# A change to a kernel

A Trainium2 kernel in raw Bass. Each change is traced through the code before it is run; then its result is given, and at the end why.

## The reference

~~~python
import numpy as np
import jax
import jax.numpy as jnp
def _softmax(x, axis=-1):
    return jax.nn.softmax(x, axis=axis)
def _gelu(x):
    return jax.nn.gelu(x, approximate=True)
def _silu(x):
    return jax.nn.silu(x)
def _sigmoid(x):
    return jax.nn.sigmoid(x)
def _layernorm(x, axis=-1, eps=1e-5):
    m = jnp.mean(x, axis=axis, keepdims=True)
    v = jnp.var(x, axis=axis, keepdims=True)
    return (x - m) / jnp.sqrt(v + eps)
def _scatter_add(tgt, idx, src, axis=0):
    return tgt.at[idx].add(src)
def _segment_sum(src, seg, n):
    return jax.ops.segment_sum(src, seg, n)
kernel_name = 'mk_adj_resnorm_d2_adj_64_948a06'
def setup_inputs(seed: int = 0):
    np.random.seed(seed)
    _w = jnp.asarray
    def _rec_inputs():
        import jax
        import jax.numpy as jnp
        _gk = jax.random.key(seed)
        x = -0.006082 + 1.001 * jax.random.normal(jax.random.fold_in(_gk, 1), (128, 128, 64), jnp.float32)
        _w = (1.0 + jnp.arange(128, dtype=jnp.float32)) ** -0.5
        _w = _w / _w.mean()
        _pij = jnp.clip(0.0625 * _w[:, None] * _w[None, :], 0.0, 1.0)
        _a = jax.random.uniform(jax.random.fold_in(_gk, 2), (128, 128, 128)) < _pij
        _a = jnp.logical_or(_a, jnp.swapaxes(_a, -1, -2))
        _a = jnp.logical_or(_a, jnp.eye(128, dtype=bool))
        _af = _a.astype(jnp.float32)
        _af = _af * jax.random.uniform(jax.random.fold_in(_gk, 3), (128, 128, 128), jnp.float32, 0.05, 4.42607)
        adj = _af
        return x, adj
    x, adj = _rec_inputs()
    def _L0_gnn_setup():
        import jax, jax.numpy as jnp
        import numpy as np
        key = jax.random.key(seed)
        ks = jax.random.split(key, 6)
        B, N, F, H, O = (2, 512, 64, 192, 64)
        x = jax.random.normal(ks[0], (B, N, F), dtype=jnp.float32)
        adj = jax.random.normal(ks[1], (B, N, N), dtype=jnp.float32)
        W1 = jax.random.normal(ks[2], (2 * F, H), dtype=jnp.float32) * (1.0 / np.sqrt(2 * F))
        b1 = jax.random.normal(ks[3], (H,), dtype=jnp.float32) * 0.02
        W2 = jax.random.normal(ks[4], (H, O), dtype=jnp.float32) * (1.0 / np.sqrt(H))
        b2 = jax.random.normal(ks[5], (O,), dtype=jnp.float32) * 0.02
        return {'x': x, 'adj': adj, 'W1': W1, 'b1': b1, 'W2': W2, 'b2': b2}
    _L0_gnn_all = _L0_gnn_setup()
    _L0_gnn_in = {k: v for k, v in _L0_gnn_all.items() if k in ('W1', 'b1', 'W2', 'b2', )}
    del _L0_gnn_all
    def _L1_gnn_setup():
        import jax, jax.numpy as jnp
        import numpy as np
        B, N, H = (4, 4096, 64)
        key = jax.random.key(seed)
        ks = jax.random.split(key, 12)
        s = 1.0 / np.sqrt(H)
        h = jax.random.normal(ks[0], (B, N, H), dtype=jnp.float32)
        A = jax.random.uniform(ks[1], (B, N, N), dtype=jnp.float32)
        W1 = jax.random.normal(ks[2], (H, H), dtype=jnp.float32) * s
        b1 = jnp.zeros((H,), dtype=jnp.float32)
        W2 = jax.random.normal(ks[3], (H, H), dtype=jnp.float32) * s
        b2 = jnp.zeros((H,), dtype=jnp.float32)
        W_ih = jax.random.normal(ks[4], (3 * H, H), dtype=jnp.float32) * s
        b_ih = jnp.zeros((3 * H,), dtype=jnp.float32)
        W_hh = jax.random.normal(ks[5], (3 * H, H), dtype=jnp.float32) * s
        b_hh = jnp.zeros((3 * H,), dtype=jnp.float32)
        return {'h': h, 'A': A, 'W1': W1, 'b1': b1, 'W2': W2, 'b2': b2, 'W_ih': W_ih, 'b_ih': b_ih, 'W_hh': W_hh, 'b_hh': b_hh}
    _L1_gnn_all = _L1_gnn_setup()
    _L1_gnn_in = {k: v for k, v in _L1_gnn_all.items() if k in ('W1', 'b1', 'W2', 'b2', 'W_ih', 'b_ih', 'W_hh', 'b_hh', )}
    del _L1_gnn_all
    return {
        "x": x,
        "adj": adj,
        "L0_gnn_W1": _L0_gnn_in["W1"],
        "L0_gnn_b1": _L0_gnn_in["b1"],
        "L0_gnn_W2": _L0_gnn_in["W2"],
        "L0_gnn_b2": _L0_gnn_in["b2"],
        "L1_gnn_W1": _L1_gnn_in["W1"],
        "L1_gnn_b1": _L1_gnn_in["b1"],
        "L1_gnn_W2": _L1_gnn_in["W2"],
        "L1_gnn_b2": _L1_gnn_in["b2"],
        "L1_gnn_W_ih": _L1_gnn_in["W_ih"],
        "L1_gnn_b_ih": _L1_gnn_in["b_ih"],
        "L1_gnn_W_hh": _L1_gnn_in["W_hh"],
        "L1_gnn_b_hh": _L1_gnn_in["b_hh"],
    }
def reference(x, adj, L0_gnn_W1, L0_gnn_b1, L0_gnn_W2, L0_gnn_b2, L1_gnn_W1, L1_gnn_b1, L1_gnn_W2, L1_gnn_b2, L1_gnn_W_ih, L1_gnn_b_ih, L1_gnn_W_hh, L1_gnn_b_hh):
    import jax
    import jax.numpy as jnp
    def _L0_gnn_ref(x, adj, W1, b1, W2, b2):
        import jax, jax.numpy as jnp
        import numpy as np
        F = x.shape[-1]
        mask = (adj > 0.0).astype(x.dtype)
        W1a, W1b = (W1[:F], W1[F:])
        xj_proj = x @ W1a
        diff = x[:, :, None, :] - x[:, None, :, :]
        h = jax.nn.relu(xj_proj[:, :, None, :] + diff @ W1b + b1)
        hm = jnp.einsum('bjkh,bjk->bjh', h, mask)
        deg = jnp.sum(mask, axis=-1)
        return hm @ W2 + deg[..., None] * b2
    def _L1_gnn_ref(h, A, W1, b1, W2, b2, W_ih, b_ih, W_hh, b_hh):
        import jax, jax.numpy as jnp
        import numpy as np
        B, N, H = (4, 4096, 64)
        m = jax.nn.relu(jnp.einsum('bnh,hk->bnk', h, W1) + b1)
        m = jax.nn.relu(jnp.einsum('bnh,hk->bnk', m, W2) + b2)
        msg = jax.nn.relu(jnp.einsum('bij,bjh->bih', A, m))
        gi = jnp.einsum('bnh,gh->bng', msg, W_ih) + b_ih
        gh = jnp.einsum('bnh,gh->bng', h, W_hh) + b_hh
        i_r, i_z, i_n = jnp.split(gi, 3, axis=-1)
        h_r, h_z, h_n = jnp.split(gh, 3, axis=-1)
        r = jax.nn.sigmoid(i_r + h_r)
        z = jax.nn.sigmoid(i_z + h_z)
        n = jnp.tanh(i_n + r * h_n)
        return (1.0 - z) * n + z * h
    x = _layernorm(x + _L0_gnn_ref(x, adj, L0_gnn_W1, L0_gnn_b1, L0_gnn_W2, L0_gnn_b2), axis=-1)
    x = _layernorm(x + _L1_gnn_ref(x, adj, L1_gnn_W1, L1_gnn_b1, L1_gnn_W2, L1_gnn_b2, L1_gnn_W_ih, L1_gnn_b_ih, L1_gnn_W_hh, L1_gnn_b_hh), axis=-1)
    return x
_drawn_inputs = setup_inputs
def setup_inputs(seed=0):
    import zlib
    import numpy as np
    out = dict(_drawn_inputs(seed))
    spreads = {'L1_gnn_b1': (0.0, 0.1),
     'L1_gnn_b2': (0.0, 0.1),
     'L1_gnn_b_ih': (0.0, 0.8),
     'L1_gnn_b_hh': (0.0, 0.8)}
    factors = {'L0_gnn_b1': 3.024}
    for name, (base, spread) in spreads.items():
        noise = np.random.default_rng([zlib.crc32(name.encode()), seed]).standard_normal(out[name].shape)
        drawn = base * np.exp(spread * noise) if base else spread * noise
        out[name] = jnp.asarray(drawn.astype(out[name].dtype))
    for name, factor in factors.items():
        out[name] = (out[name] * factor).astype(out[name].dtype)
    return out
~~~

## The kernel

This version passes the check below. Parts that the changes do not touch are left out, as marked.

~~~python
from contextlib import ExitStack
import numpy as np
import concourse.bass as bass
from concourse import mybir
F32 = mybir.dt.float32
BF16 = mybir.dt.bfloat16
I32 = mybir.dt.int32
ALU = mybir.AluOpType
ACT = mybir.ActivationFunctionType
AX = mybir.AxisListType
NB = 128
N = 128
F = 64
H = 192
GB = 8
NG = NB // GB
PG = GB // 2
NP = NB // 2
# ... lines 19 to 23 left out
CI = 0
CTX = CI + 128
# ... lines 26 to 34 left out
NC = CC1 + 64
def constants():
    c = np.zeros((128, NC), np.float32)
    i = np.arange(128)
    c[:, CI:CI + 128] = np.eye(128)
# ... lines 40 to 52 left out
class Queues:
# ... lines 54 to 58 left out
    def put(self, engine, make, waits=(), done=None, n=1):
        token = None
        if done:
            if done not in self.sems:
                self.sems[done] = self.sem(done)
                self.value[done] = 0
            self.value[done] += n
            token = (done, self.value[done])
        self.lists[engine].append((make, [w for w in waits if w], done, n))
        return token
    def run(self, name, engine):
        seen = {}
        for make, waits, done, n in self.lists[name]:
            need = {}
            for s, v in waits:
# ... lines 74 to 78 left out
            last = make(engine)
            if done:
                last.then_inc(self.sems[done], n)
def build(nc, adj, adjt, xt, w1, w1bt, b1, w2, b2, w1g, b1g, w2g, b2g, wih, bih, whh, bhh, cst, out):
    ctx = ExitStack()
    with ctx:
        def sb(name, shape, dt=F32):
            return ctx.enter_context(nc.sbuf_tensor(name, shape, dt))
        q = Queues(lambda name: ctx.enter_context(nc.semaphore(name)))
        T = {}
        def put(*args, **kw):
            return q.put(*args, **kw)
        def tk(name, i):
            return T.get((name, i))
        cs = sb("cs", [128, NC])
# ... lines 94 to 99 left out
        on3 = sb("on3", [128, 128], BF16)
        wuv = sb("wuv", [128, 2 * H + F])
# ... lines 102 to 110 left out
        br = sb("br", [3, H + F], BF16)
# ... lines 112 to 120 left out
        AT = [sb(f"AT{i}", [128, GB, 128]) for i in range(3)]
        XT = [sb(f"XT{i}", [128, PG, 128]) for i in range(3)]
        M8 = sb("M8", [128, GB, 128], BF16)
        RK = sb("RK", [128, GB, 128], BF16)
        Q8 = [sb(f"Q8{i}", [128, GB, 128], BF16) for i in range(2)]
        CM = sb("CM", [128, GB, NTH])
        NV = sb("NV", [128, GB], BF16)
        N12 = [sb(f"N12{i}", [128, GB], BF16) for i in range(2)]
# ... lines 129 to 135 stand in the diff
        SS = sb("SS", [128, 2, 128], BF16)
        SE = sb("SE", [128, 2, 128], BF16)
        OV = sb("OV", [128, 2, 128], BF16)
        OVF = sb("OVF", [128, 2, 128])
        GS = sb("GS", [128, 512], BF16)
        OK = [sb(f"OK{i}", [128, C1, 512], BF16) for i in range(2)]
        OK0 = [sb(f"OKX{i}", [128, C0 - C1, 256], BF16) for i in range(2)]
        OT = [sb(f"OT{i}", [128, 2, 128]) for i in range(2)]
        UV = [sb(f"UV{i}", [128, 2, H]) for i in range(2)]
# ... lines 145 to 147 left out
        S = [sb(f"S{i}", [128, 2, H]) for i in range(2)]
        Z = sb("Z", [128, 2, H])
        MT = [sb(f"MT{i}", [128, 2, 128]) for i in range(3)]
        ST = sb("ST", [128, 512])
        XR = [sb(f"XR{i}", [128, GB, F]) for i in range(2)]
        X1 = sb("X1", [128, GB, F])
        SQ = sb("SQ", [128, GB, F])
        st = sb("st", [128, 4, GB])
        XG = sb("XG", [128, PG, 128])
        M1 = sb("M1", [128, PG, 128])
        M2 = sb("M2", [128, GB, F])
        MS = sb("MS", [128, PG, 128])
        GR = sb("GR", [128, 512])
        GZ = sb("GZ", [128, 512])
        GN = sb("GN", [128, 512])
        GT = sb("GT", [128, 512])
        fb = sb("fb", [128, 1], BF16)
        fi = sb("fi", [1, 1], I32)
# ... lines 166 to 183 stand in the diff
            t_ms = put("gpsimd", lambda e, t=t: e.memset(t, 0.0), (), "ms")
        t_ms = put("gpsimd", lambda e: e.memset(st[:, 3, :], -0.5), (), "ms")
        t_one = put("gpsimd", lambda e: e.memset(on3[:], 1.0), (), "ones")
        t_c = dma(cs[:], cst, "dc")
        for h in range(2):
            dma(wa[64 * h:64 * h + 64, :], w1[0:F, :], "dw")
            dma(wuv[64 * h:64 * h + 64, H + F:2 * H + F], w1[F:2 * F, :], "dw")
# ... lines 191 to 194 left out
        dma(b2r[:], b2.rearrange("(a n) -> a n", a=1).to_broadcast([3, F]), "dw")
        dma(bs[:, 0, 0:H], b1.rearrange("(a n) -> a n", a=1).to_broadcast([3, H]), "dw")
        t_w = dma(bs[:, 1, 0:F], b2g.rearrange("(a n) -> a n", a=1).to_broadcast([3, F]), "dw")
        def load(g):
            T["A8", g] = dma(A8[g % 2][:], adj[:, g * GB:(g + 1) * GB, :], f"dA{g % 2}", [tk("mask", g - 2)])
            T["XT", g] = dma(XT[g % 3][:], xt[:, g * PG:(g + 1) * PG, :], f"dY{g % 3}",
                             [tk("o0", PG * (g - 3) + PG - 1)])
            T["AT", g] = dma(AT[g % 3][:], adjt[:, g * GB:(g + 1) * GB, :], f"dT{g % 3}",
                             [tk("mt", PG * (g - 3) + PG - 1), tk("msg", g - 3)])
        load(0)
        for h in range(2):
            s = slice(64 * h, 64 * h + 64)
# ... lines 207 to 215 left out
        for d, s in ((idb[:], CI), (trx[:], CTX), (tri[:], CTI), (iot[:], CIO)):
            put("vector", lambda e, d=d, s=s: e.tensor_copy(d, cs[:, s:s + 128]), [t_c], "cb")
        put("vector", lambda e: e.tensor_copy(rst[:], cs[:, CRS:CRS + GB * 128]), [], "cb")
        put("vector", lambda e: e.tensor_copy(mlr[:], cs[0:2, CML:CML + 384]), [], "cb")
        put("vector", lambda e: e.tensor_copy(BDC[:, 0:64], cs[:, CC0:CC0 + 64]), [], "cb")
        t_cb = put("vector", lambda e: e.tensor_copy(BDC[:, 64:128], cs[:, CC1:CC1 + 64]), [], "cb")
        t_wu = put("vector", lambda e: e.tensor_tensor(wuv[:, 0:H], wa[:], wuv[:, H + F:2 * H + F], ALU.add), [t_w], "wu")
        t = put("vector", lambda e: e.tensor_reduce(wst[:, 0:2], w2r[:], AX.X, ALU.add), [t_w], "wc")
        t = put("vector", lambda e: e.scalar_tensor_tensor(
            w2c[:], wst[:, 0:2].unsqueeze(2).to_broadcast([128, 2, F]), -1.0 / F, w2r[:], ALU.mult, ALU.add), [t], "wc")
        t_w2 = t
        t = put("vector", lambda e: e.tensor_reduce(wst[0:3, 2:3], b2r[:], AX.X, ALU.add), [], "wc")
        t = put("vector", lambda e: e.scalar_tensor_tensor(
            bs[:, 0, H:H + F], wst[0:3, 2:3].to_broadcast([3, F]), -1.0 / F, b2r[:], ALU.mult, ALU.add), [t, t_ms], "wc")
        w = [t]
        for i in range(3):
            src = bs if i == 0 else be
            t = put("vector", lambda e, i=i, src=src: e.tensor_copy(bp[:, :, i, :], src[:]), w, "bp")
            if i < 2:
                t = put("vector", lambda e, i=i, src=src: e.tensor_tensor(be[:], src[:], bp[:, :, i, :], ALU.subtract),
                        [t], "bp")
            w = [t]
        for i in range(3):
            sel = cs[0:3, CSL + i:CSL + i + 1]
            if i == 0:
                t = put("vector", lambda e, i=i, sel=sel: e.tensor_scalar(be[:], bp[:, :, i, :], sel, None, ALU.mult),
                        [t_c] + w, "bp")
            else:
                t = put("vector", lambda e, i=i, sel=sel: e.scalar_tensor_tensor(
                    be[:], bp[:, :, i, :], sel, be[:], ALU.mult, ALU.add), [t], "bp")
        put("vector", lambda e: e.tensor_copy(br[:], be[:, 0, :]), [t], "bp")
# ... lines 247 to 253 stand in the diff
                e.matmul(PS[s, b, 0:F], wbt[:, 0, :], w2c[:, 0, :], start=True, stop=False)
                last = e.matmul(PS[s, b, 0:F], wbt[:, 1, :], w2c[:, 1, :], start=False, stop=True)
            return last
# ... lines 257 to 263 stand in the diff
                               [T["A8", g], tk("q8", g - 1)], "mask")
            yield
            T["rk", g] = put("vector", lambda e: e.tensor_tensor_scan(
                RK[:].rearrange("p b n -> p (b n)"), rst[:], M8[:].rearrange("p b n -> p (b n)"), 0.0, ALU.mult, ALU.add),
                [T["mask", g], t_cb, tk("nn", g - 1)], "rk")
            yield
            T["q8", g] = put("vector", lambda e: e.tensor_tensor(Q8[i][:], M8[:], RK[:], ALU.mult),
                             [T["rk", g], tk("gp", PG * (g - 2) + PG - 1)], "q8")
            a = put("vector", lambda e: e.tensor_tensor(
                CM[:], RK[:, :, 127:128].to_broadcast([128, GB, NTH]),
                cs[:, CTH:CTH + NTH].unsqueeze(1).to_broadcast([128, GB, NTH]), ALU.is_gt),
                [T["rk", g]], "cm")
            def red(e):
                with nc.allow_low_precision(reason="counts up to 15"):
                    return e.tensor_reduce(NV[:], CM[:], AX.X, ALU.add)
            a = put("vector", red, [a, tk("off", g - 1)], "nv")
# ... lines 280 to 286 stand in the diff
            T["off", g] = put("tensor", off, [a] + w, "off")
            s = slice(g * GB, (g + 1) * GB)
            t = put("vector", lambda e: e.scalar_tensor_tensor(
                NN[:, s], NV[:], -float(C1), RK[:, :, 127], ALU.mult, ALU.add), [], "nn")
# ... lines 291 to 309 stand in the diff
                put("vector", lambda e, a=a, cc=cc: e.tensor_scalar(SS[:, a, :], iot[:], VO[:, cc:cc + 1], None, ALU.is_ge),
# ... lines 311 to 379 stand in the diff
        count = [0]
        def quad(p, t, r, n):
            i, m = p % 2, count[0]
            count[0] += 1
            def gather(e):
                for a in range(2):
# ... lines 386 to 397 stand in the diff
            elif r == 0:
                dst, w = TA[i][t][:], tk(f"close{t}", p - 2)
            else:
                ring[0] += 1
                k = ring[0]
                dst, w = TR[k % 4][:], tk("add", k - 4)
            T[f"mx{t}", p] = T["m", m] = mx = put("vector", lambda e: e.tensor_tensor(dst, src, u, ALU.max),
                                                  [ga, T["uv" if t else "u", p], w], "max")
            if n == 2 and r:
                T["acc", t, p] = T["add", k] = put("gpsimd", lambda e: e.tensor_tensor(
                    TA[i][t][:], TA[i][t][:], dst, ALU.add), [mx, T.get(("acc", t, p))], "add")
        ring = [0]
        def own(p):
            i, g = p % 2, p // PG
            t = put("vector", lambda e: e.tensor_tensor(S[i][:], TA[i][0][:, :, 0, :], TA[i][0][:, :, 1, :], ALU.add),
                    [T["acc", 0, p], tk("st", p - 2)], "s0")
            T["close0", p] = t
            yield
            t = put("vector", lambda e: e.tensor_tensor(S[i][:], S[i][:], TS[i][:], ALU.add), [t, T["mx0", p]], "s0")
            for a in range(2):
                T["s0", p] = put("vector", lambda e, a=a: e.scalar_tensor_tensor(
                    S[i][:, a, :], RU[i][:, a, :], NN[:, 2 * p + a:2 * p + a + 1], S[i][:, a, :], ALU.mult, ALU.add),
                    [t, T["ru", p], T["nn", g]], "s0")
        def tail(p, dense=False):
            g, j, i = p // PG, p % PG, p % 2
            if not dense:
                yield
# ... lines 425 to 469 stand in the diff
            T["sq"] = a = put("vector", lambda e: e.tensor_reduce(st[:, 1, :], SQ[:], AX.X, ALU.add), [a, T.get("rs")], "ln")
            a = put("vector", lambda e: e.tensor_scalar(st[:, 2, :], st[:, 1, :], F * EPS, None, ALU.add), [a], "ln")
            a = put("gpsimd", lambda e: e.tensor_tensor(st[:, 2, :], st[:, 2, :], st[:, 3, :], ALU.pow), [a, t_ms], "pow")
            yield
            yield
            T[done] = T["rs"] = put("vector", lambda e: e.scalar_tensor_tensor(
                dst, src, F ** 0.5, st[:, 2, :].unsqueeze(2).to_broadcast([128, GB, F]), ALU.mult, ALU.mult), [a], "ln")
        def layer1(g, where=None):
# ... lines 478 to 517 stand in the diff
                    last = e.matmul(PS[s, b, 128 * (k // 2):128 * (k // 2) + 128], M2[:, k, :], AT[g % 3][:, k, :],
# ... lines 519 to 554 stand in the diff
            t = put("gpsimd", lambda e: e.tensor_tensor(GT[:], XGf, GN[:], ALU.subtract), [t], "gd")
            t = put("gpsimd", lambda e: e.tensor_tensor(GT[:], GT[:], GZ[:], ALU.mult), [t, t_z], "gd")
# ... lines 557 to 563 stand in the diff
                                    start=True, stop=True)
                return last
            a = put("tensor", yt, [t] + w, "yt")
# ... lines 567 to 573 stand in the diff
            where = slice(g * GB, (g + 1) * GB) if where is None else where
            T["out", g] = dma(out[:, where, :], YO[:], "out", [T["yo", g]])
        def finish(gen):
            for _ in gen:
                pass
        finish(ranks(0))
        finish(prep(0))
        parts = [(0, r, min(2, C0 - r)) for r in range(0, C0, 2)] + [(1, r, 2) for r in range(0, C1, 2)]
        deep = iter(())
        clock = 0
        for p in range(NP):
            g, j = p // PG, p % PG
            nxt = prep(p + 1) if p + 1 < NP else iter(())
            prv = tail(p - 1) if p else iter(())
            if j == 0 and g and g + 1 < NG:
                load(g + 1)
            if j == 0:
                rk = ranks(g + 1) if g + 1 < NG else iter(())
            for n, (t, r, k) in enumerate(parts):
                quad(p, t, r, k)
                next(prv, 0)
                next(nxt, 0)
                if j == 1:
                    next(rk, 0)
                if t and r == 2:
                    mine = own(p)
                if t and r >= 2:
                    next(mine, 0)
                clock += 1
# ... lines 603 to 625 stand in the diff
                def _(e):
                    q.run("tensor", e)
                @block.vector
                def _(e):
                    q.run("vector", e)
                @block.scalar
                def _(e):
                    q.run("scalar", e)
                @block.gpsimd
                def _(e):
                    q.run("gpsimd", e)
                @block.sync
                def _(e):
                    q.run("sync", e)
                    e.wait_ge(q.sems["out"], q.value["out"])
                    if "flag" in q.sems:
                        e.wait_ge(q.sems["flag"], q.value["flag"])
        emit(q)
        over = nc.values_load(fi[:], min_val=0, max_val=128)
        with nc.If(over > 0):
# ... lines 646 to 652 stand in the diff
                T["AT", 0] = dma(AT[0][:], adjt[:, here, :], "dT")
                T["XT", 0] = dma(XT[0][:], xt[:, bass.ds(gv * PG, PG), :], "dY")
                t_mk = put("vector", lambda e: e.tensor_scalar(A8[0][:], A8[0][:], 0.0, None, ALU.is_gt), [T["A8", 0]], "mask")
                m = 0
# ... lines 657 to 667 stand in the diff
                        for r in range(32):
                            def spread(e, a=a, r=r, m=m):
                                for s in range(4):
                                    k = 4 * r + s
                                    last = e.matmul(PS[:, 2 * (m % 2) + s // 2, 256 * (s % 2):256 * (s % 2) + H],
                                                    cs[:, CI + k:CI + k + 1].to_broadcast([128, 128]), E1[:, a, :],
                                                    start=True, stop=True)
                                return last
                            T["ga", p] = ga = put("tensor", spread, [T["u", p], tk("m", m - 2)], "ga")
                            src = PS[:, 2 * (m % 2):2 * (m % 2) + 2, :].rearrange("p b (s n) -> p (b s) n", s=2)[:, :, 0:H]
                            t = TR[0][:].rearrange("p a s n -> p (a s) n")
                            w = T["m", m] = put("vector", lambda e, t=t, src=src, a=a, p=p: e.tensor_tensor(
                                t, src, UA[p % 3][:, a:a + 1, 0:H].to_broadcast([128, 4, H]), ALU.max), [ga, T["u", p], t_z], "max")
                            w = put("vector", lambda e, t=t, a=a, p=p, r=r: e.tensor_tensor(
                                t, t, A8[0][:, 2 * p + a, 4 * r:4 * r + 4].unsqueeze(2).to_broadcast([128, 4, H]), ALU.mult),
                                [w, t_mk], "md")
                            dst = S[i][:, a, :] if r == 0 else TS[0][:, 0, :]
                            w = put("vector", lambda e, t=t, dst=dst: e.tensor_reduce(
                                dst, t.rearrange("p s n -> p n s"), AX.X, ALU.add), [w, tk("st", p - 2)], "rd")
                            if r:
                                w = put("vector", lambda e, i=i, a=a: e.tensor_tensor(
                                    S[i][:, a, :], S[i][:, a, :], TS[0][:, 0, :], ALU.add), [w], "z")
                            T["s", p] = t_z = w
                            m += 1
                    finish(tail(p, dense=True))
                finish(layer1(0, here))
# ... lines 694 to 697 left out
def kernel(x, adj, L0_gnn_W1, L0_gnn_b1, L0_gnn_W2, L0_gnn_b2, L1_gnn_W1, L1_gnn_b1, L1_gnn_W2, L1_gnn_b2,
           L1_gnn_W_ih, L1_gnn_b_ih, L1_gnn_W_hh, L1_gnn_b_hh):
    import concourse.bacc as _bacc
    from concourse.bass_utils import run_bass_kernel_spmd as _run
# ... lines 702 to 732 left out
~~~

## The check

Each version is built for the chip and then run in the instruction-level simulator with its race detector on. The run must end, and the outputs must be finite and agree with the reference within bounds. A version can fail by a data race, a semaphore race, a deadlock, NaN or inf, wrong values, a read of memory that it has not written, or a refusal by the build. The simulator fills memory that was never written with NaN and refuses most reads of bytes that still belong to an earlier tile.

## Change 1, to the kernel above

~~~diff
--- before.py
+++ after.py
@@ -129,7 +129,7 @@
         VO = sb("VO", [128, NB])
         VE = sb("VE", [128, NB])
         NN = sb("NN", [128, NB])
-        UA = [sb(f"UA{i}", [128, 2, H + F]) for i in range(3)]
+        UA = [sb(f"UA{i}", [128, 2, 2 * H + F]) for i in range(3)]
         RU = [sb(f"RU{i}", [128, 2, H]) for i in range(2)]
         VP = [sb(f"VP{i}", [128, 3, 2, H], BF16) for i in range(2)]
         E1 = sb("E1", [128, 2, H])
@@ -166,18 +166,24 @@
         Y = sb("Y", [128, GB, F])
         YO = sb("YO", [128, GB, F])
         PS = ctx.enter_context(nc.psum_tensor("PS", [128, 8, 512], F32))
-        freed = {}
-        def bank(b, n=1):
-            waits = [w for i in range(n) for w in freed.pop(b + i, [])]
-            for i in range(n):
-                assert (b + i) not in held
-                held.add(b + i)
+        freed = {6: [], 7: []}
+        held = set()
+        def spare(n=1):
+            while len(held) > 2 - n:
+                yield
+        def take(n=1):
+            b = min(x for x in (6, 7) if x not in held)
+            if n == 1 and turn[0] % 2 and not held:
+                b = 7
+            turn[0] += 1
+            waits = [w for i in range(n) for w in freed[b + i]]
+            held.update(range(b, b + n))
             return b, waits
-        def free(b, tokens, n=1):
+        turn = [0]
+        def release(b, token, n=1):
             for i in range(n):
                 held.remove(b + i)
-                freed[b + i] = list(tokens)
-        held = set()
+                freed[b + i] = [token]
         def dma(dst, src, done, waits=()):
             return put("sync", lambda e: e.dma_start(dst, src), waits, done, 16)
         for t in (BD1[:], BD2[:], BI[:], BH[:], wbt[:], w2r[:], bs[:]):
@@ -247,7 +253,7 @@
         t_b = put("vector", lambda e: e.tensor_copy(
             br2[:], be[:, 1, 0:F].unsqueeze(1).to_broadcast([3, GB, F])), [], "bp")
         t_gb = put("vector", lambda e: e.tensor_tensor(gbs[:], gb[:, 0:2], gb[:, 3:5], ALU.add), [t_g], "gbs")
-        b, w = bank(6)
+        b, w = take()
         def ww(e, b=b):
             for h in range(2):
                 s = slice(64 * h, 64 * h + 64)
@@ -257,7 +263,7 @@
         t_ww = put("tensor", ww, [t_w, t_w2] + w, "ww")
         t_wb = put("vector", lambda e, b=b: e.tensor_scalar(wuv[:, H:H + F], PS[:, b, 0:F], -1.0, None, ALU.mult),
                    [t_ww], "wb")
-        free(b, [t_wb])
+        release(b, t_wb)
         def ranks(g):
             i = g % 2
             T["mask", g] = put("vector", lambda e: e.tensor_scalar(M8[:], A8[i][:], 0.0, None, ALU.is_gt),
@@ -280,7 +286,8 @@
             yield
             T["n12", g] = put("vector", lambda e: e.tensor_scalar(N12[i][:], NV[:], float(C1), None, ALU.mult),
                               [a, tk("gp", PG * (g - 2) + PG - 1)], "n12")
-            b, w = bank(6)
+            yield from spare()
+            b, w = take()
             def off(e, b=b):
                 e.matmul(PS[:, b, 0:GB], trx[:], NV[:], start=True, stop=True)
                 return e.matmul(PS[:, b, GB:2 * GB], tri[:], NV[:], start=True, stop=True)
@@ -291,19 +298,14 @@
             T["nn", g] = put("vector", lambda e: e.tensor_scalar(NN[:, s], NN[:, s], -float(C0), None, ALU.add), [t], "nn")
             put("vector", lambda e: e.tensor_copy(VO[:, s], PS[:, b, 0:GB]), [T["off", g]], "vo")
             T["vo", g] = put("vector", lambda e: e.tensor_copy(VE[:, s], PS[:, b, GB:2 * GB]), [], "vo")
-            free(b, [T["vo", g]])
-        def products(e, x, p):
-            for a in range(2):
-                s = slice(64 * a, 64 * a + 64)
-                e.matmul(PS[:, 4 + a, 0:2 * H + F], x[s, p % PG, :], wuv[s, :], start=True, stop=False)
-            for a in range(2):
-                last = e.matmul(PS[:, 4 + a, 0:H + F], on3[0:3, :], br[:], start=False, stop=True)
-            return last
+            release(b, T["vo", g])
+        def products(e, x, p, a):
+            s = slice(64 * a, 64 * a + 64)
+            e.matmul(PS[:, 6 + a, 0:2 * H + F], x[s, p % PG, :], wuv[s, :], start=True, stop=False)
+            return e.matmul(PS[:, 6 + a, 0:H + F], on3[0:3, :], br[:], start=False, stop=True)
         def prep(p):
             g, j, i = p // PG, p % PG, p % 2
             gi = g % 2
-            b, w = bank(4, 2)
-            T["uvp", p] = put("tensor", lambda e: products(e, XT[g % 3], p), [T["XT", g], t_wu, t_wb, t_b, t_one] + w, "uvp")
             s2 = slice(2 * j, 2 * j + 2)
             for a in range(2):
                 cc = 2 * p + a
@@ -311,69 +313,71 @@
                     [T["vo", g], t_cb, tk("ov", p - 1)], "ss")
                 T["ss", p] = put("vector", lambda e, a=a, cc=cc: e.tensor_scalar(
                     SE[:, a, :], iot[:], VE[:, cc:cc + 1], None, ALU.is_ge), [tk("gp", p - 1)], "ss")
-            T["mt", p] = put("gpsimd", lambda e: e.tensor_scalar(MT[p % 3][:], AT[g % 3][:, s2, :], 0.0, None, ALU.is_gt),
-                             [T["AT", g], tk("o0", p - 3)], "mt")
-            yield
-            T["v1", p] = put("scalar", lambda e: e.activation(VP[i][:, 0, :, :], PS[:, 4:6, H + F:2 * H + F], ACT.Copy),
-                             [T["uvp", p], tk("ga", p - 2)], "v1")
+            t = put("scalar", lambda e: e.activation(MT[p % 3][:], AT[g % 3][:, s2, :], ACT.Sign),
+                    [T["AT", g], tk("o0", p - 3)], "mt")
+            T["mt", p] = put("scalar", lambda e: e.activation(MT[p % 3][:], MT[p % 3][:], ACT.Relu), [t], "mt")
+            yield
+            yield from spare(2)
+            _, w = take(2)
+            t = put("tensor", lambda e: products(e, XT[g % 3], p, 0), [T["XT", g], t_wu, t_wb, t_b, t_one] + w, "uvp")
             T["ov", p] = put("vector", lambda e: e.tensor_tensor(OV[:], SS[:], SE[:], ALU.subtract),
-                             [T["ss", p], tk("gp", p - 1), tk("ovf", p - 1), tk("ot", p - 1)], "ov")
-            T["u", p] = put("scalar", lambda e: e.activation(UA[p % 3][:], PS[:, 4:6, 0:H + F], ACT.Copy),
-                            [tk("mx0", p - 3), tk("o0", p - 3)], "u")
-            T["ru", p] = put("scalar", lambda e: e.activation(RU[i][:], PS[:, 4:6, 0:H], ACT.Relu), [tk("s0", p - 2)], "ru")
-            yield
-            T["e1", p] = put("vector", lambda e: e.tensor_tensor(E1[:], PS[:, 4:6, H + F:2 * H + F], VP[i][:, 0, :, :], ALU.subtract),
-                             [T["ru", p], tk("v3", p - 1)], "e1")
+                             [T["ss", p], tk("gp", p - 1), tk("ovf", p - 1)], "ov")
+            yield
+            t = put("tensor", lambda e: products(e, XT[g % 3], p, 1), [], "uvp")
+            put("scalar", lambda e: e.activation(UA[p % 3][:], PS[:, 6:8, 0:2 * H + F], ACT.Copy),
+                [t, tk("mx0", p - 3), tk("o0", p - 3), tk("e1", p - 3)], "u")
+            T["v1", p] = T["u", p] = put("scalar", lambda e: e.activation(
+                VP[i][:, 0, :, :], PS[:, 6:8, H + F:2 * H + F], ACT.Copy), [tk("ga", p - 2)], "u")
+            release(6, T["u", p], 2)
             T["ovf", p] = put("scalar", lambda e: e.activation(OVF[:], OV[:], ACT.Copy),
                               [T["ov", p], tk("uvv", p - 1)], "ovf")
-            free(4, [T["e1", p]], 2)
-            yield
-            T["v2", p] = put("scalar", lambda e: e.activation(VP[i][:, 1, :, :], E1[:], ACT.Copy), [T["e1", p]], "v2")
-            _, wg = bank(4)
-            _, wt = bank(5)
+            yield
+            T["e1", p] = put("vector", lambda e: e.tensor_tensor(
+                E1[:], UA[p % 3][:, :, H + F:2 * H + F], VP[i][:, 0, :, :], ALU.subtract), [T["u", p], tk("v3", p - 1)], "e1")
+            T["ru", p] = put("scalar", lambda e: e.activation(RU[i][:], UA[p % 3][:, :, 0:H], ACT.Relu),
+                             [T["u", p], tk("s0", p - 2)], "ru")
+            yield from spare(2)
+            _, w = take(2)
             def gp(e):
-                o = PS[:, 4, 0:256]
+                o = PS[:, 6, 0:256]
                 e.matmul(o, mlr[0:2, 0:128], mlr[0:2, 128:384], start=True, stop=False)
                 for a in range(2):
-                    oa = PS[:, 4, 128 * a:128 * a + 128]
+                    oa = PS[:, 6, 128 * a:128 * a + 128]
                     e.matmul(oa, Q8[gi][:, 2 * j + a, :], OV[:, a, :], start=False, stop=False)
-                    last = e.matmul(oa, N12[gi][:, 2 * j + a:2 * j + a + 1].to_broadcast([128, 128]), SE[:, a, :],
-                                    start=False, stop=(a == 1))
-                return last
-            T["gp", p] = put("tensor", gp, [T["q8", g], T["n12", g], T["ov", p]] + wg, "gp")
-            pt = PS[:, 5, 0:256].bitcast(BF16)
-            def ot(e):
+                    e.matmul(oa, N12[gi][:, 2 * j + a:2 * j + a + 1].to_broadcast([128, 128]), SE[:, a, :],
+                             start=False, stop=(a == 1))
                 for a in range(2):
                     e.transpose(pt[:, 128 * a:128 * a + 128], Q8[gi][:, 2 * j + a, :], idb[:])
                 for a in range(2):
                     last = e.transpose(pt[:, 256 + 128 * a:384 + 128 * a], OV[:, a, :], idb[:])
                 return last
-            T["ot", p] = T["gp", p] = put("tensor", ot, wt, "ot")
+            pt = PS[:, 7, 0:256].bitcast(BF16)
+            T["gp", p] = put("tensor", gp, [T["q8", g], T["n12", g], T["ov", p]] + w, "gp")
+            put("scalar", lambda e: e.activation(GS[:, 0:256], pt[:, 0:256], ACT.Copy), [T["gp", p], tk("ok", p - 1)], "gs")
+            T["gs", p] = put("scalar", lambda e: e.activation(GS[:, 256:512], PS[:, 6, 0:256], ACT.Copy), [], "gs")
+            T["otc", p] = put("scalar", lambda e: e.activation(
+                OT[i][:].rearrange("p k n -> p (k n)"), pt[:, 256:512], ACT.Copy), [tk("seg", p - 2)], "gs")
+            release(6, T["otc", p], 2)
+            T["v2", p] = put("scalar", lambda e: e.activation(VP[i][:, 1, :, :], E1[:], ACT.Copy), [T["e1", p]], "v2")
             yield
             T["v3", p] = put("gpsimd", lambda e: e.tensor_tensor(VP[i][:, 2, :, :], E1[:], VP[i][:, 1, :, :], ALU.subtract),
                              [T["v2", p]], "v3")
-            put("scalar", lambda e: e.activation(GS[:, 0:256], pt[:, 0:256], ACT.Copy), [T["ot", p], tk("ok", p - 1)], "gs")
-            T["gs", p] = put("scalar", lambda e: e.activation(GS[:, 256:512], PS[:, 4, 0:256], ACT.Copy), [], "gs")
-            free(4, [T["gs", p]])
-            T["otc", p] = put("scalar", lambda e: e.activation(
-                OT[i][:].rearrange("p k n -> p (k n)"), pt[:, 256:512], ACT.Copy), [tk("seg", p - 2)], "otc")
-            free(5, [T["otc", p]])
-            yield
-            _, w = bank(4)
+            yield from spare()
+            b, w = take()
             def uvv(e):
                 for a in range(2):
-                    last = e.matmul(PS[:, 4, 256 * a:256 * a + H], OVF[:, a, :], UA[p % 3][:, a, 0:H], start=True, stop=True)
+                    last = e.matmul(PS[:, b, 256 * a:256 * a + H], OVF[:, a, :], UA[p % 3][:, a, 0:H], start=True, stop=True)
                 return last
             T["uvv", p] = put("tensor", uvv, [T["ovf", p], T["u", p]] + w, "uvv")
+            T["uv", p] = put("scalar", lambda e: e.activation(
+                UV[i][:], PS[:, b, :].rearrange("p (k n) -> p k n", k=2)[:, :, 0:H], ACT.Copy),
+                [T["uvv", p], tk("mx1", p - 2)], "uv")
+            release(b, T["uv", p])
             for r in range(C1):
                 T["ok", p] = put("vector", lambda e, r=r: e.tensor_scalar(OK[i][:, r, :], GS[:], float(r + 1), None, ALU.is_equal),
                                  [T["gs", p], tk("ga", p - 2)], "ok")
                 if r % 4 == 3:
                     yield
-            T["uv", p] = put("scalar", lambda e: e.activation(
-                UV[i][:], PS[:, 4, :].rearrange("p (k n) -> p k n", k=2)[:, :, 0:H], ACT.Copy),
-                [T["uvv", p], tk("mx1", p - 2)], "uv")
-            free(4, [T["uv", p]])
             for r in range(C1, C0):
                 T["ok", p] = put("vector", lambda e, r=r: e.tensor_scalar(
                     OK0[i][:, r - C1, :], GS[:, 0:256], float(r + 1), None, ALU.is_equal), [], "ok")
@@ -386,12 +390,12 @@
                     for s in range(n):
                         k = 256 * t + 128 * a
                         lhs = OK[i][:, r + s, k:k + 128] if r + s < C1 else OK0[i][:, r + s - C1, k:k + 128]
-                        o = PS[:, 2 * (m % 2) + a, 256 * s:256 * s + H]
+                        o = PS[:, 2 * (m % 3) + a, 256 * s:256 * s + H]
                         for c in range(3):
                             last = e.matmul(o, lhs, VP[i][:, c, a, :], start=(c == 0), stop=(c == 2))
                 return last
-            T["ga", p] = ga = put("tensor", gather, [T["ok", p], T["v1", p], T["v2", p], T["v3", p], tk("m", m - 2)], "ga")
-            src = PS[:, 2 * (m % 2):2 * (m % 2) + 2, :].rearrange("p b (s n) -> p b s n", s=2)[:, :, 0:n, 0:H]
+            T["ga", p] = ga = put("tensor", gather, [T["ok", p], T["v1", p], T["v2", p], T["v3", p], tk("m", m - 3)], "ga")
+            src = PS[:, 2 * (m % 3):2 * (m % 3) + 2, :].rearrange("p b (s n) -> p b s n", s=2)[:, :, 0:n, 0:H]
             u = (UV[i] if t else UA[p % 3])[:, :, 0:H].unsqueeze(2).to_broadcast([128, 2, n, H])
             if n == 1:
                 dst, w = TS[i][:].unsqueeze(2), tk("s0", p - 2)
@@ -425,45 +429,46 @@
                 T["close1", p] = t = put("vector", lambda e: e.tensor_tensor(
                     Z[:], TA[i][1][:, :, 0, :], TA[i][1][:, :, 1, :], ALU.add), [T["acc", 1, p], tk("seg", p - 1)], "z")
                 yield
-                b, w = bank(6)
-                def seg(e):
+                yield from spare()
+                b, w = take()
+                def seg(e, b=b):
                     for a in range(2):
-                        last = e.matmul(PS[:, 6, 256 * a:256 * a + H], OT[i][:, a, :], Z[:, a, :], start=True, stop=True)
+                        last = e.matmul(PS[:, b, 256 * a:256 * a + H], OT[i][:, a, :], Z[:, a, :], start=True, stop=True)
                     return last
                 T["seg", p] = t = put("tensor", seg, [t, T["otc", p]] + w, "seg")
                 yield
-                T["s", p] = put("vector", lambda e: e.tensor_tensor(
-                    S[i][:], S[i][:], PS[:, 6, :].rearrange("p (k n) -> p k n", k=2)[:, :, 0:H], ALU.add),
+                T["s", p] = put("vector", lambda e, b=b: e.tensor_tensor(
+                    S[i][:], S[i][:], PS[:, b, :].rearrange("p (k n) -> p k n", k=2)[:, :, 0:H], ALU.add),
                     [t, T["s0", p]], "s")
-                free(6, [T["s", p]])
+                release(b, T["s", p])
                 yield
-            b, w = bank(6)
-            def stp(e):
+            yield from spare()
+            b, w = take()
+            def stp(e, b=b):
                 for a in range(2):
-                    e.transpose(PS[:, 6, 128 * a:128 * a + 128], S[i][:, a, 0:128], cs[:, CI:CI + 128])
-                    last = e.transpose(PS[0:64, 6, 256 + 128 * a:384 + 128 * a], S[i][:, a, 128:H], cs[:, CI:CI + 128])
+                    e.transpose(PS[:, b, 128 * a:128 * a + 128], S[i][:, a, 0:128], cs[:, CI:CI + 128])
+                    last = e.transpose(PS[0:64, b, 256 + 128 * a:384 + 128 * a], S[i][:, a, 128:H], cs[:, CI:CI + 128])
                 return last
             T["st", p] = put("tensor", stp, [T["s", p], t_c] + w, "st")
-            yield
-            put("scalar", lambda e: e.activation(ST[:, 0:256], PS[:, 6, 0:256], ACT.Copy), [T["st", p], tk("o0", p - 1)], "stc")
-            T["stc", p] = put("scalar", lambda e: e.activation(ST[0:64, 256:512], PS[0:64, 6, 256:512], ACT.Copy), [], "stc")
-            free(6, [T["stc", p]])
-            yield
-            b, w = bank(6)
-            def o0(e):
+            put("scalar", lambda e, b=b: e.activation(ST[:, 0:256], PS[:, b, 0:256], ACT.Copy), [T["st", p], tk("o0", p - 1)], "stc")
+            T["stc", p] = put("scalar", lambda e, b=b: e.activation(ST[0:64, 256:512], PS[0:64, b, 256:512], ACT.Copy), [], "stc")
+            release(b, T["stc", p])
+            yield
+            yield from spare()
+            b, w = take()
+            def o0(e, b=b):
                 for a in range(2):
-                    o = PS[:, 6, 64 * a:64 * a + 64]
+                    o = PS[:, b, 64 * a:64 * a + 64]
                     e.matmul(o, XT[g % 3][:, j, :], BDC[:, 64 * a:64 * a + 64], start=True, stop=False)
                     e.matmul(o, MT[p % 3][:, a, :], UA[p % 3][:, a, H:H + F], start=False, stop=False)
                     e.matmul(o, ST[:, 128 * a:128 * a + 128], w2c[:, 0, :], start=False, stop=False)
                     last = e.matmul(o, ST[0:64, 256 + 128 * a:384 + 128 * a], w2c[0:64, 1, :], start=False, stop=True)
                 return last
             T["o0", p] = put("tensor", o0, [T["stc", p], T["mt", p], T["u", p], t_w2, t_cb] + w, "o0")
-            yield
-            T["xr", p] = put("scalar", lambda e: e.activation(
-                XR[g % 2][:, 2 * j:2 * j + 2, :].rearrange("p a n -> p (a n)"), PS[:, 6, 0:128], ACT.Copy),
+            T["xr", p] = put("scalar", lambda e, b=b: e.activation(
+                XR[g % 2][:, 2 * j:2 * j + 2, :].rearrange("p a n -> p (a n)"), PS[:, b, 0:128], ACT.Copy),
                 [T["o0", p], tk("x1", g - 2)], "xr")
-            free(6, [T["xr", p]])
+            release(b, T["xr", p])
         def norm(src, dst, waits, done):
             a = put("scalar", lambda e: e.activation(SQ[:], src, ACT.Square), waits + [T.get("sq")], "sq")
             yield
@@ -478,40 +483,41 @@
             for _ in norm(XR[g % 2][:], X1[:], [T["xr", PG * g + PG - 1], tk("y", g - 1)], ("x1", g)):
                 yield
             yield
-            b, w = bank(7)
+            yield from spare()
+            b, w = take()
             def xg(e, b=b):
                 for k in range(PG):
                     last = e.transpose(PS[:, b, 128 * k:128 * k + 128],
                                        X1[:, 2 * k:2 * k + 2, :].rearrange("p a n -> p (a n)"), cs[:, CI:CI + 128])
                 return last
             a = put("tensor", xg, [T["x1", g], t_c] + w, "xg")
-            yield
             XGf = XG[:].rearrange("p k n -> p (k n)")
             T["xgc", g] = put("scalar", lambda e, b=b: e.activation(XGf, PS[:, b, :], ACT.Copy),
                               [a, tk("h", g - 1)], "xgc")
-            free(b, [T["xgc", g]])
-            yield
-            b, w = bank(7)
+            release(b, T["xgc", g])
+            yield
+            yield from spare()
+            b, w = take()
             a = put("tensor", lambda e, b=b: e.matmul(PS[:, b, :], BD1[:], XGf, start=True, stop=True),
                     [T["xgc", g], t_g] + w, "m1")
-            yield
             a = put("scalar", lambda e, b=b: e.activation(M1[:].rearrange("p k n -> p (k n)"), PS[:, b, :], ACT.Relu,
                                                           bias=gb[:, 6:7]), [a, t_g], "m1c")
-            free(b, [a])
-            yield
-            b, w = bank(7)
+            release(b, a)
+            yield
+            yield from spare()
+            b, w = take()
             def m2(e, b=b):
                 e.matmul(PS[:, b, :], on3[0:3, :], br2[:].rearrange("p b n -> p (b n)"), start=True, stop=False)
                 for k in range(PG):
                     last = e.matmul(PS[:, b, 128 * k:128 * k + 128], M1[:, k, :], BD2[:], start=False, stop=(k == PG - 1))
                 return last
             a = put("tensor", m2, [a] + w, "m2")
-            yield
             a = put("scalar", lambda e, b=b: e.activation(M2[:].rearrange("p b n -> p (b n)"), PS[:, b, :], ACT.Relu),
                     [a], "m2c")
-            free(b, [a])
-            yield
-            b, w = bank(7)
+            release(b, a)
+            yield
+            yield from spare()
+            b, w = take()
             def msg(e, b=b):
                 for k in range(GB):
                     s = slice(64 * (k % 2), 64 * (k % 2) + 64)
@@ -519,36 +525,37 @@
                                     start=True, stop=True)
                 return last
             T["msg", g] = put("tensor", msg, [a, T["AT", g]] + w, "msg")
-            yield
             MSf = MS[:].rearrange("p k n -> p (k n)")
             t_m = put("scalar", lambda e, b=b: e.activation(MSf, PS[:, b, :], ACT.Relu), [T["msg", g]], "msc")
-            free(b, [t_m])
+            release(b, t_m)
             yield
             for k, dst in ((0, GR), (1, GZ)):
-                b, w = bank(7)
+                yield from spare()
+                b, w = take()
                 def gate(e, b=b, k=k):
                     e.matmul(PS[:, b, :], BH[:, k, :], XGf, start=True, stop=False)
                     return e.matmul(PS[:, b, :], BI[:, k, :], MSf, start=False, stop=True)
                 a = put("tensor", gate, [t_m] + w, "gate")
-                yield
                 a = put("scalar", lambda e, b=b, dst=dst, k=k: e.activation(dst[:], PS[:, b, :], ACT.Sigmoid,
                                                                             bias=gbs[:, k:k + 1]), [a, t_gb], "sig")
-                free(b, [a])
+                release(b, a)
                 if k == 0:
                     t_r = a
                 else:
                     t_z = a
-            b, w = bank(7)
+            yield from spare()
+            b, w = take()
             a = put("tensor", lambda e, b=b: e.matmul(PS[:, b, :], BH[:, 2, :], XGf, start=True, stop=True), w, "gate")
             yield
             t = put("vector", lambda e, b=b: e.scalar_tensor_tensor(GT[:], PS[:, b, :], gb[:, 5:6], GR[:], ALU.add, ALU.mult),
                     [a, t_r, t_g], "gt")
-            free(b, [t])
-            b, w = bank(7)
+            release(b, t)
+            yield from spare()
+            b, w = take()
             a = put("tensor", lambda e, b=b: e.matmul(PS[:, b, :], BI[:, 2, :], MSf, start=True, stop=True), w, "gate")
             yield
             t = put("vector", lambda e, b=b: e.tensor_tensor(GT[:], PS[:, b, :], GT[:], ALU.add), [a, t], "gt")
-            free(b, [t])
+            release(b, t)
             yield
             t = put("scalar", lambda e: e.activation(GN[:], GT[:], ACT.Tanh, bias=gb[:, 2:3]), [t], "tanh")
             yield
@@ -557,7 +564,8 @@
             yield
             t = T["h", g] = put("gpsimd", lambda e: e.tensor_tensor(GT[:], GT[:], GN[:], ALU.add), [t], "h")
             yield
-            b, w = bank(7)
+            yield from spare()
+            b, w = take()
             def yt(e, b=b):
                 for k in range(PG):
                     last = e.matmul(PS[:, b, 128 * k:128 * k + 128], GT[:, 128 * k:128 * k + 128], BDC[:],
@@ -567,7 +575,7 @@
             yield
             T["y", g] = put("vector", lambda e, b=b: e.tensor_tensor(
                 Y[:].rearrange("p b n -> p (b n)"), PS[:, b, :], X1[:].rearrange("p b n -> p (b n)"), ALU.add), [a], "y")
-            free(b, [T["y", g]])
+            release(b, T["y", g])
             yield
             for _ in norm(Y[:], YO[:], [T["y", g], tk("out", g - 1)], ("yo", g)):
                 yield
@@ -603,23 +611,18 @@
                 if j and (clock % 4):
                     next(deep, 0)
             finish(mine)
-            finish(prv)
-            finish(nxt)
-            if j == 1:
-                finish(rk)
+            left = [prv, nxt] + ([rk] if j == 1 else []) + ([deep] if j else [])
+            while any([next(c, 0) is None for c in left[:2 + (j == 1) + 2 * (j == 3)]]):
+                pass
             if j == 0 and g:
                 deep = layer1(g - 1)
-            if j == 3:
-                finish(deep)
         finish(tail(NP - 1))
         finish(layer1(NG - 1))
         a = put("vector", lambda e: e.tensor_reduce(st[:, 0, 0:1], VE[:], AX.X, ALU.max),
                 [T["vo", NG - 1], T["yo", NG - 1]], "flag")
         a = put("vector", lambda e: e.tensor_scalar(fb[:], st[:, 0, 0:1], float(LIMIT), None, ALU.is_gt), [a], "flag")
-        _, w = bank(6)
-        a = put("tensor", lambda e: e.matmul(PS[0:1, 6, 0:1], fb[:], on3[:, 0:1], start=True, stop=True), [a] + w, "fsum")
+        a = put("tensor", lambda e: e.matmul(PS[0:1, 6, 0:1], fb[:], on3[:, 0:1], start=True, stop=True), [a] + freed[6], "fsum")
         a = put("vector", lambda e: e.tensor_copy(fi[:], PS[0:1, 6, 0:1]), [a], "flag")
-        free(6, [a])
         def emit(q):
             with nc.Block() as block:
                 @block.tensor
@@ -646,7 +649,7 @@
             with nc.Fori(0, NG) as gv:
                 q = Queues(lambda name: ctx.enter_context(nc.semaphore("g_" + name)))
                 T.clear()
-                freed.clear()
+                freed.update({6: [], 7: []})
                 t_one = t_wu = t_b = t_wb = t_c = t_g = t_gb = t_ms = t_w2 = t_cb = None
                 here = bass.ds(gv * GB, GB)
                 T["A8", 0] = dma(A8[0][:], adj[:, here, :], "dA")
@@ -657,11 +660,13 @@
                 t_z = None
                 for p in range(PG):
                     i = p % 2
-                    a = put("tensor", lambda e, p=p: products(e, XT[0], p), [T["XT", 0], tk("u", p - 1)], "uvp")
-                    put("scalar", lambda e, p=p: e.activation(UA[p % 3][:], PS[:, 4:6, 0:H + F], ACT.Copy),
+                    a = put("tensor", lambda e, p=p: (products(e, XT[0], p, 0), products(e, XT[0], p, 1))[1],
+                            [T["XT", 0], tk("u", p - 1)] + freed[6] + freed[7], "uvp")
+                    put("scalar", lambda e, p=p: e.activation(UA[p % 3][:, :, 0:H + F], PS[:, 6:8, 0:H + F], ACT.Copy),
                         [a, tk("s", p - 3), tk("o0", p - 3)], "u")
-                    T["u", p] = put("scalar", lambda e: e.activation(E1[:], PS[:, 4:6, H + F:2 * H + F], ACT.Copy),
+                    T["u", p] = put("scalar", lambda e: e.activation(E1[:], PS[:, 6:8, H + F:2 * H + F], ACT.Copy),
                                     [tk("ga", p - 1)], "u")
+                    freed.update({6: [T["u", p]], 7: [T["u", p]]})
                     T["mt", p] = put("gpsimd", lambda e, p=p: e.tensor_scalar(
                         MT[p % 3][:], AT[0][:, 2 * p:2 * p + 2, :], 0.0, None, ALU.is_gt), [T["AT", 0], tk("o0", p - 3)], "mt")
                     for a in range(2):
~~~

### Trace

1. The diff by hunk.
   - `UA`: 256 to 448 columns, three buffers.
   - Allocator: `bank/free` become `spare/take/release` over PSUM banks 6 and 7, with `held`, `freed`, `turn`.
   - `ww`, `ranks`: the new allocator.
   - `products`: split per `a`, into banks 6 and 7.
   - `prep`: MT moves from gpsimd to scalar (Sign, Relu). UA copies all 448 columns. `e1` and `ru` read UA instead of PSUM. `gp` and `ot` merge. `uv` moves earlier.
   - `quad`: `m % 2` becomes `m % 3`, banks 0 to 5, wait `m - 3`.
   - `tail`, `layer1`: new allocator, fewer yields.
   - Main loop: a joint drain. Flag and dense path adapted.

2. Allocator. Can a bank be reused without its readers' wait? `take` collects `freed[b + i]` for each bank taken, and `release` replaces that list with the last reader's token. `take(2)` follows `spare(2)`, so `held` is empty and b = 6. In the generators `take(1)` follows `spare()`; it gives 6 or 7 by the parity of `turn` when none is held, else the free one. First trip: `ww` gets 6 with no waits, then `release(6, t_wb)`. The next single take has turn 1 and bank 7; a later user of 6 waits for `t_wb`.

3. Generation-time spinning: can `spare` loop for ever? `next(c, 0)` is None while a generator lives. At j = 0 and 2 the slice covers `prv`, `nxt`; at j = 1 also `rk`; at j = 3 `left` has three entries, all drained, `deep` included. So at j = 1 or 2 `deep` may be suspended holding one bank (it does so only across the single yields of the two vector-read gates and of `yt`). A `spare()` still finds the other bank, but `spare(2)` in `prep` would spin. `prep` reaches its two `spare(2)` points at its steps 1 and 3, while `deep` is still stepped on three clocks of four, so a hold lasts a step or two. The constants `C0`, `C1` are in lines left out; with `NTH` counts "up to 15" the part list should be well longer than that. Low risk, not closed to zero.

4. Runtime deadlock. Every wait is a token that `put` already returned, so emission order is a topological order of all queues. No cycle is possible. The danger is instead a `tk` that returns None because its producer has not been emitted yet.

5. That question for OT. In iteration q, `nxt` is `prep(q+1)` and `prv` is `tail(q-1)`, sharing `OT[i]`. `otc` waits `tk("seg", p - 2)`, that is seg(q-1), which must be emitted first. n = 0: tail yields; prep emits mt.
   n = 1: tail emits close1; prep takes both banks.
   n = 2: tail finds `held` = 2 and yields; prep emits the second product, releases.
   n = 3: tail (stepped first) takes a bank, emits seg, yields holding it; prep emits e1, ru, and `spare(2)` yields.
   n = 4: tail emits s and releases; prep emits gp and otc.
   If `deep` holds a bank at n = 1, prep is delayed and tail gets seg at n = 2. If `deep` takes one after n = 2, tail still has the other. Seg always precedes otc, so the wait is real.

6. UA. Writer: scalar, waits `mx0`, `o0`, `e1` of p-3. Readers: max on vector (mx0), e1 on vector, uvv and o0 on tensor, ru on scalar. Does uvv(p-3) need a wait? It precedes o0(p-3) in the PE queue, whose matmuls complete in program order by the Trainium skill's PSUM page. ru(p-3) is earlier on the writing engine than stc(p-3), whose token o0(p-3) waits for, so the writer's wait on o0(p-3) covers it too. o0(p-3) was emitted a full iteration before. Closed.

7. `u` and `v1`. Both activations increment "u"; T["u", p] is the second, value 2p+2. e1 waits for it, covering the UA copy and VP[:,0]. ru waits for it too. `release(6, T["u", p], 2)` comes after both PSUM reads. Columns 256 to 447 of UA are the V products from the first matmul of `products`, as `e1` formerly read from PSUM. 448 floats fit one 512-float bank.

8. Products split. Waits for both banks sit on the first put; the second, with `[]`, follows on the same tensor queue. Nothing else can use 6 or 7 meanwhile, since both are held. Each bank's `start=True` matmul is followed by its own accumulation only.

9. gp merged. Bank 6 holds the ranks, bank 7 the bf16 transposes. T["gp", p] is now signalled by the last transpose, so the removed `tk("ot", p - 1)` on OV is covered by `tk("gp", p - 1)`; Q8's wait on gp likewise covers the transposes. GS copies wait gp and `ok` of p-1; `otc` is the last of three scalar reads before the release. Their "gs" increments come from one engine.

10. E1 and VP. E1 waits `v3` of p-1, which waits v2, its other reader. VP[:,0] waits `ga` of p-2; v2 and v3 follow transitively. RU waits `s0` of p-2, emitted an iteration earlier.

11. MT. Sign of adj is 0 or 1, since adj is nonnegative; Relu changes nothing. The in-place Relu waits for Sign's token. The AT load waits for the second "mt" and for `msg`. o0 waits T["mt", p]. ScalarE may read and write SBUF.

12. Quad ring. Trip m uses banks 2(m%3), +1; m = 0, 1, 2 give 0-1, 2-3, 4-5. m = 3 waits T["m", 0], the max reading banks 0-1. Banks 4 and 5 have no other user left.

13. Tail and layer1. Each lambda binds `b=b`; in `prep` and `ranks` the name `b` is assigned once. Both gates of the loop carry t_m; sigmoid tokens release their banks. M1, M2 and MS rewrites wait on tensor work queued after the old readers. GR and GZ follow xgc, which waits `h` of g-1.

14. Flag and dense path. fsum waits `freed[6]`. Dense products wait `freed[6] + freed[7]`, and `freed` is updated with u before `tail`. Space: UA grows by 4608 bytes per partition; the total cannot be formed with constants left out.

15. The riskiest new access is the early OT rewrite, closed by tail taking its single bank before `yield from spare(2)` lets gp through. The residue is the j = 1 or 2 drain with `deep` holding a bank, and unseen space. The forecast is a pass.

Verdict before the run: it passes the check (chance of passing: 80 in 100).

### Result

The version passed the check.

## Why change 1 passed

A near version gave wrong values:

~~~text
output 0 (128, 128, 64): relative error 3.145e-01 (under 2e-2 is asked for); farthest at (32, 112, 20): -2.9437708854675293 for 1.7658625841140747
~~~

From that version to this one:

~~~diff
--- before.py
+++ after.py
@@ -432,5 +432,5 @@
                 yield from spare()
                 b, w = take()
-                def seg(e):
+                def seg(e, b=b):
                     for a in range(2):
                         last = e.matmul(PS[:, b, 256 * a:256 * a + H], OT[i][:, a, :], Z[:, a, :], start=True, stop=True)
@@ -438,5 +438,5 @@
                 T["seg", p] = t = put("tensor", seg, [t, T["otc", p]] + w, "seg")
                 yield
-                T["s", p] = put("vector", lambda e: e.tensor_tensor(
+                T["s", p] = put("vector", lambda e, b=b: e.tensor_tensor(
                     S[i][:], S[i][:], PS[:, b, :].rearrange("p (k n) -> p k n", k=2)[:, :, 0:H], ALU.add),
                     [t, T["s0", p]], "s")
~~~

`put` only stores `make`; `Queues.run` calls it after all generation, at `emit(q)`. In `tail` the name `b` is rebound by each `take()`: for `seg`, then `stp`, then `o0`. A closure reading `b` late would find `o0`'s bank. `def seg(e, b=b)` and `lambda e, b=b:` freeze the bank at emission, so the matmul, the vector add and the waits `w` from `take()` all concern the same bank.

The near version lacked exactly these two bindings and returned finite wrong values, relative error 3.145e-01. There `seg` and its add still agreed with each other on a bank, but on the one taken for `o0`; the waits and the `held` entry belonged to the bank taken for `seg`. Where the two banks differ, `seg` writes a bank that another user may hold, and no wait taken for that bank stands on `seg`. Likely one of them overwrote the other's sums; the message names no pair. Before the change these bodies named `PS[:, 6, ...]` literally, so late evaluation did not matter.

The rule comes from the code: Python resolves a free variable when the function runs, and here that is after the generator has ended.

On a chip. No chip run of this version is shown, and a pass in the simulator leaves that open.

The trace in hindsight. Step 13 decided it: "Each lambda binds `b=b`; in `prep` and `ranks` the name `b` is assigned once". Read literally, the first half is too wide: the GN Tanh and Z lambdas bind no `b`, and need none; in the printed lines of `tail` and `layer1`, every body that uses `b` binds it. The step did not say why binding matters, and step 15 named the OT rewrite as riskiest, while the near run failed on the binding.

Other numbers recount: 3 × 2 × 192 × 4 = 4608 bytes, and "u" reaches 2p+2. Step 3's spin doubt and step 14's space doubt rested on left-out lines; this pass settles both for the checker's build.

To carry over. When a fixed PSUM bank becomes a variable in code whose instruction bodies are stored and run later, check that each body freezes the bank at emission wherever the name is rebound afterwards, and that its waits are for that same bank.
